# A change to a kernel

A Trainium2 kernel in raw Bass. Each change is traced through the code before it is run; then its result is given, and at the end why.

## The inputs

The reference program's inputs, by name, type and shape:

~~~text
L0_attn_x: float32 [4, 512, 256]
L0_attn_wq: float32 [256, 256]
L0_attn_wk: float32 [64, 256]
L0_attn_wv: float32 [64, 256]
L0_attn_wo: float32 [256, 256]
L0_ffn_SU_ug: float32 [256]
L0_ffn_SU_dp: float32 [1024]
L0_ffn_Wscale_ug: float32 [2048]
L0_ffn_Wscale_dp: float32 [256]
L0_ffn_W_up: float32 [1024, 256]
L0_ffn_W_gate: float32 [1024, 256]
L0_ffn_W_down: float32 [256, 1024]
L1_attn_weight_qkv: float32 [768, 256]
L1_attn_weight_out: float32 [256, 256]
L1_ffn_gate_weight: float32 [64, 256]
L1_ffn_e_score_correction_bias: float32 [64]
L1_ffn_gate_proj: float32 [64, 176, 256]
L1_ffn_up_proj: float32 [64, 176, 256]
L1_ffn_down_proj: float32 [64, 256, 176]
~~~

## The kernel

This version passes the check below. Parts that the changes do not touch are left out, as marked.

~~~python
import numpy as np
from contextlib import ExitStack
import concourse.bass as bass
from concourse import mybir
F32 = mybir.dt.float32
BF16 = mybir.dt.bfloat16
FP16 = mybir.dt.float16
U32 = mybir.dt.uint32
I32 = mybir.dt.int32
ALU = mybir.AluOpType
ACT = mybir.ActivationFunctionType
AX = mybir.AxisListType
P = 128
B, T, D = 4, 512, 256
TOK = B * T
NT = TOK // P
TPB = T // P
KD = D // P
# ... lines 19 to 33 left out
NE, TOPK, NG, TOPG = 64, 8, 8, 4
EPG = NE // NG
INTER1 = 176
HI1 = INTER1 // 2
RSCALE = 2.5
NBLK = (TOK * TOPK + NE * P) // P
BPN = 48
assert NBLK == TPB * BPN
NLOAD = NBLK + 4
ROW = D + NE
# ... lines 44 to 51 stand in the diff
def sbuf(ctx, nc, name, shape, dt=F32):
    return ctx.enter_context(nc.sbuf_tensor(name, shape, dt))
def psum(ctx, nc, name, shape, dt=F32):
    return ctx.enter_context(nc.psum_tensor(name, shape, dt))
def sems(ctx, nc, *names):
    return [ctx.enter_context(nc.semaphore(n)) for n in names]
def prime(eng, *semaphores):
    for s in semaphores:
        eng.sem_inc(s, 1)
def apart(eng, sem):
    eng.sem_inc(sem, 1)
class Chain:
    def __init__(self, eng, sem):
        self.eng, self.sem, self.base, self.n = eng, sem, 0, 0
    def did(self, ins):
        ins.then_inc(self.sem, 1)
        self.n += 1
    def last(self):
        self.eng.wait_ge(self.sem, self.base + self.n)
    def step(self, ins):
        self.did(ins)
        self.last()
    def enter(self, i, per):
        self.start = self.n
        self.base = i * per
    def leave(self, count, per):
        assert self.n - self.start == per, (self.n - self.start, per)
        self.base, self.n = 0, self.start + count * per
def layer0_dense(nc, t, x_sb, v_pad):
    ctx = ExitStack()
    with ctx:
        ident = sbuf(ctx, nc, "a_ident", [P, P])
# ... lines 84 to 111 left out
        sg = sbuf(ctx, nc, "a_sg", [P, 2, T])
        hT = sbuf(ctx, nc, "a_hT", [P, NI0, T])
        ps_gu = psum(ctx, nc, "a_ps_gu", [P, 4, 512])
# ... lines 115 to 117 left out
        (const_in, had_in, wgu_in, wd_in, wqkv_in, scale_in, dve_step, pool_step, had_ready, had_copied,
         down_had, down_copied, var_ready, std_ready, xn_ready, xT_ready, xT_copied,
         qkv_ready, qkv_copied, parts_ready, partsT_ready, partsT_copied, stored, gu_ready,
         silu_ready, h_ready, down_ready, added, w_ready, v_clear) = sems(
# ... lines 122 to 126 left out
        x_in = sems(ctx, nc, *(f"a_x_in{b}" for b in range(B)))
        block = ctx.enter_context(nc.Block())
        @block.sync
        def _(sp):
            prime(sp, stored)
            sp.dma_start(had[:, :, :], t["had"]).then_inc(had_in, 16)
            for m, name in enumerate(("w_gateT", "w_upT")):
                sp.dma_start(w_raw[:, :, m, :],
                             t[name].rearrange("(k p) i -> p k i", p=P)).then_inc(wgu_in, 16)
            sp.dma_start(wd_raw[:, :, :], t["w_downT"].rearrange("(j p) d -> p j d", p=P))\
              .then_inc(wd_in, 16)
            with sp.Fori(0, B) as n:
                sp.wait_ge(partsT_copied, 1 + (n + 1) * TPB)
                sp.dma_start(t["qk_parts"][bass.ds(n, 1)].rearrange("b m p s -> p (b m) s"),
                             stage[:, :, :]).then_inc(stored, 16)
            sp.wait_ge(stored, 1 + B * 16)
        @block.gpsimd
        def _(pool):
            pool.memset(v_pad[:, :, :, :], 0.0).then_inc(v_clear, 1)
            pool.wait_ge(v_clear, 1)
            pool.memset(v_pad[:, :, :, HD:HD + 1], 1.0).then_inc(v_clear, 1)
            ch = Chain(pool, pool_step)
            pool.wait_ge(down_copied, 1)
            src, dst = wd_a, wd_b
            for h in (1, 2, 4):
                a = src[:, :, :].rearrange("p (u r h) d -> p u r (h d)", r=2, h=h)
                o = dst[:, :, :].rearrange("p (u r h) d -> p u r (h d)", r=2, h=h)
                ch.did(nc.gpsimd.tensor_tensor(o[:, :, 0, :], a[:, :, 0, :], a[:, :, 1, :], ALU.add))
                ch.step(nc.gpsimd.tensor_tensor(o[:, :, 1, :], a[:, :, 0, :], a[:, :, 1, :], ALU.subtract))
                src, dst = dst, src
            pool.wait_ge(scale_in, 64)
            for j in range(NI0):
                ch.did(nc.gpsimd.tensor_scalar(dst[:, j, :], src[:, j, :], su_dp[:, j:j + 1], None,
                                               ALU.mult))
            ch.last()
            scale = ws_dp[:, :].rearrange("p (a d) -> p a d", a=1).to_broadcast([P, NI0, D])
            nc.gpsimd.tensor_tensor(w_down[:, :, :], dst[:, :, :], scale, ALU.mult).then_inc(w_ready, 1)
        @block.scalar
        def _(act):
# ... lines 166 to 173 left out
            for b in range(B):
                act.dma_start(x_sb[:, TPB * b:TPB * (b + 1), :],
                              t["x"][T * b:T * (b + 1), :].rearrange("(i p) d -> p i d", p=P))\
                   .then_inc(x_in[b], 16)
            act.dma_start(ident[:, :], t["ident"]).then_inc(const_in, 16)
# ... lines 179 to 184 left out
            for m in range(KD):
                for w in range(2):
                    for c in range(2):
                        s = (m * 2 + w) * 2 + c
                        act.wait_ge(had_ready, s + 1)
                        nc.scalar.activation(w_gu[:, m, w, c * 512:(c + 1) * 512], ps_gu[:, s % 4, :],
                                             ACT.Copy, scale=su_ug[:, m:m + 1]).then_inc(had_copied, 1)
# ... lines 192 to 194 left out
            nc.scalar.activation(wd_a[:, :, :].rearrange("p (c a) d -> p c (a d)", c=4),
                                 ps_gu[:, :, :], ACT.Copy).then_inc(down_copied, 1)
            act.wait_ge(v_clear, 2)
            with act.Fori(0, B) as n:
                act.wait_ge(gu_ready, 1 + n * NI0)
                for i in range(TPB):
                    act.wait_ge(xT_ready, 1 + n * TPB + i + 1)
                    nc.scalar.activation(xnT[:, :, i * P:(i + 1) * P],
                                         ps_x[:, i % 2, 0:D].rearrange("p (k c) -> p k c", k=KD),
                                         ACT.Copy).then_inc(xT_copied, 1)
                act.wait_ge(parts_ready, 1 + n * TPB * 2)
                for i in range(TPB):
                    act.wait_ge(qkv_ready, n * TPB + i + 1)
                    nc.scalar.activation(qk[:, i, :], ps_qkv[:, 0:QK], ACT.Copy).then_inc(qkv_copied, 1)
# ... lines 209 to 216 left out
                for i in range(NI0):
# ... lines 218 to 222 left out
                    nc.scalar.activation(sg[:, i % 2, :], ps_gu[:, 2 * (i % 2), :], ACT.Silu,
                                         scale=ws_ug[:, 1, i:i + 1]).then_inc(silu_ready, 1)
# ... lines 225 to 229 left out
        def _(dve):
# ... lines 231 to 244 left out
            PER = TPB * 10
            with dve.Fori(0, B) as n:
# ... lines 247 to 284 left out
                def gate(i):
                    dve.wait_ge(silu_ready, n * NI0 + i + 1)
                    if i == 0:
                        dve.wait_ge(down_ready, 1 + n * TPB)
                    nc.vector.scalar_tensor_tensor(hT[:, i, :], ps_gu[:, 2 * (i % 2) + 1, :],
                                                   ws_ug[:, 0, i:i + 1], sg[:, i % 2, :],
                                                   ALU.mult, ALU.mult).then_inc(h_ready, 1)
# ... lines 292 to 306 left out
        def _(pe):
# ... lines 308 to 381 left out
def layer0_attention(nc, t, v_pad, yn):
    ctx = ExitStack()
    with ctx:
        ident = sbuf(ctx, nc, "b_ident", [P, P])
# ... lines 386 to 401 left out
        ps_y = psum(ctx, nc, "b_ps_y", [P, 512])
# ... lines 403 to 410 left out
        block = ctx.enter_context(nc.Block())
# ... lines 412 to 416 left out
        def _(sp):
            sp.dma_start(mask[:, :], t["mask"]).then_inc(mask_in, 16)
            def load_k(b):
# ... lines 420 to 423 left out
                for i in range(NP_):
                    for j in range(NP_):
                        r = (i * NP_ + j) * HD
                        slot, row = ((6, 0), (7, 0), (7, 64))[j]
# ... lines 428 to 466 left out
        def _(act):
            prime(act, exp_done, y_copied)
            for b in range(B):
                with act.Fori(0, REP) as h:
                    hi = h + b * REP
                    def copy_y(G):
                        act.wait_ge(pv_done, 1 + hi * 2 + G + 1)
                        act.wait_ge(yT_ready, 1 + hi * 2)
                        nc.scalar.activation(y_raw[:, G, :], ps_y[:, :], ACT.Copy).then_inc(y_copied, 1)
                    act.wait_ge(pv_done, 1 + hi * 2)
                    for g in range(HKV):
                        gi = hi * HKV + g
                        for u in range(3):
                            act.wait_ge(st_ready, gi * 3 + u + 1)
                            n = UCOL[u + 1] - UCOL[u]
                            nc.scalar.activation(probs[:, g, UCOL[u]:UCOL[u + 1]], ps_e[:, u, 0:n],
                                                 ACT.Exp, scale=SCALE0).then_inc(exp_done, 1)
                        if g == 6:
                            copy_y(0)
                    copy_y(1)
        @block.vector
        def _(dve):
# ... lines 489 to 552 left out
        def _(pe):
            prime(pe, pv_done, yT_ready)
            for ph in range(B + 1):
# ... lines 556 to 630 left out
                if ph < B:
# ... lines 632 to 636 left out
                    nc.tensor.transpose(ps_t[:, 0, :], rowmax[:, :, :, :].rearrange("p g r a -> p (g r a)"),
                                        ident[:, :]).then_inc(mT_ready, 1)
def layer1_front(nc, t, x_sb, yn, qkv1, logits):
    ctx = ExitStack()
    with ctx:
        ident = sbuf(ctx, nc, "c_ident", [P, P])
# ... lines 643 to 648 left out
        xT = sbuf(ctx, nc, "c_xT", [P, 2, KD, P])
# ... lines 650 to 656 left out
        ps_xT = psum(ctx, nc, "c_ps_xT", [P, 512])
        ps_r = psum(ctx, nc, "c_ps_r", [P, 512])
        ps_qkv = psum(ctx, nc, "c_ps_qkv", [P, 2, 2, 512])
        (w_in, step, y_ready, yT_ready, yT_copied, o_ready, var_ready, std_ready, xn_ready,
         xn_stored, xT_ready, xT_copied, r_ready, r_copied, qkv_ready, qkv_copied, waits) = sems(
            ctx, nc, *("c_" + s for s in (
                "w_in step y_ready yT_ready yT_copied o_ready var_ready std_ready xn_ready "
                "xn_stored xT_ready xT_copied r_ready r_copied qkv_ready qkv_copied waits").split()))
        block = ctx.enter_context(nc.Block())
# ... lines 666 to 674 left out
        def _(sp):
            prime(sp, xn_stored)
            sp.dma_start(ident[:, :], t["ident"]).then_inc(w_in, 16)
            for w, name in ((w_o, "woT"), (w_r, "routerT"), (w_qkv, "w_qkv1T")):
                sp.dma_start(w[:, :, :], t[name].rearrange("(k p) i -> p k i", p=P)).then_inc(w_in, 16)
            def store(n, r, more):
                sp.wait_ge(xn_ready, n + 1)
                sp.dma_start(t["rows"][0:TOK].rearrange("(n p) d -> n p d", p=P)[bass.ds(n, 1), :, 0:D]
                             .rearrange("a p d -> p (a d)"), xn[:, r, :])\
                  .then_inc(xn_stored, 16)
            tiles(sp, store)
            sp.wait_ge(xn_stored, 1 + NT * 16)
        @block.gpsimd
        def _(pool):
            def copy(n, r, more):
                pool.wait_ge(yT_ready, 1 + (n + (r - 1) if r else n))
                nc.gpsimd.tensor_copy(y_cur[:, r, :], tile_of(yn, n)).then_inc(y_ready, 1)
            tiles(pool, copy)
        @block.scalar
        def _(act):
            prime(act, yT_copied, xT_copied, r_copied, qkv_copied)
            def copy_yT(n, r):
                act.wait_ge(yT_ready, 1 + n + 1)
                nc.scalar.activation(yT[:, r], ps_yT[:, 0:D].rearrange("p (k c) -> p k c", k=KD),
                                     ACT.Copy).then_inc(yT_copied, 1)
# ... lines 700 to 705 left out
            def tile(n, r, more):
                act.wait_ge(xT_ready, 1 + n + 1)
                nc.scalar.activation(xT[:, r], ps_xT[:, 0:D].rearrange("p (k c) -> p k c", k=KD),
                                     ACT.Copy).then_inc(xT_copied, 1)
# ... lines 710 to 714 left out
                nc.scalar.activation(tile_of(logits, n), ps_r[:, 0:NE], ACT.Copy).then_inc(r_copied, 1)
                act.wait_ge(qkv_ready, n + 1)
                nc.scalar.activation(tile_of(qkv1, n).rearrange("p (a c) -> p a c", a=2),
                                     ps_qkv[:, r, :, 0:384], ACT.Copy).then_inc(qkv_copied, 1)
            tiles(act, tile)
        @block.vector
        def _(dve):
            prime(dve, var_ready)
            ch = Chain(dve, step)
            def tile(n, r):
                dve.wait_ge(o_ready, n + 1)
                x = tile_of(x_sb, n)
                ch.step(nc.vector.tensor_tensor(x, x, ps_o[:, 0:D], ALU.add))
                apart(dve, waits)
                ch.step(nc.vector.bn_stats(stats[:, :], x))
                apart(dve, waits)
                ch.step(nc.vector.bn_aggr(mv[:, :], stats[:, :]))
                nc.vector.tensor_scalar(var[:, :], mv[:, 1:2], EPS, None, ALU.add).then_inc(var_ready, 1)
                dve.wait_ge(std_ready, n + 1)
                ch.step(nc.vector.reciprocal(rstd[:, :], std[:, :]))
                dve.wait_ge(xT_ready, 1 + (n - 1 if r else n))
                dve.wait_ge(xn_stored, 1 + ((n - 1 if r else n) * 16))
                nc.vector.tensor_scalar(xn[:, r, :], x, mv[:, 0:1], rstd[:, :],
                                        ALU.subtract, ALU.mult).then_inc(xn_ready, 1)
# ... lines 739 to 744 left out
        def _(pe):
            prime(pe, yT_ready, xT_ready)
            pe.wait_ge(w_in, 64)
            def transpose_y(n, r):
                pe.wait_ge(y_ready, n + 1)
                pe.wait_ge(yT_copied, 1 + n)
# ... lines 751 to 754 left out
            def output(n, r):
                pe.wait_ge(yT_copied, 1 + n + 1)
# ... lines 757 to 760 left out
                ins.then_inc(o_ready, 1)
# ... lines 762 to 764 left out
            def tile(n, r, more):
# ... lines 766 to 768 left out
                pe.wait_ge(xT_copied, 1 + n)
# ... lines 770 to 772 left out
                ins.then_inc(xT_ready, 1)
                if more == 2:
                    transpose_y(n + 2, r)
                pe.wait_ge(xT_copied, 1 + n + 1)
# ... lines 777 to 782 left out
                for c in range(2):
                    for k in range(KD):
                        ins = nc.tensor.matmul(ps_qkv[:, r, c, 0:384], xT[:, r, k, :],
                                               w_qkv[:, k, c * 384:(c + 1) * 384],
# ... lines 787 to 793 stand in the diff
        sums = sbuf(ctx, nc, "d_sums", [P, 2, P], BF16)
        order = sbuf(ctx, nc, "d_order", [P, 2, NG, NG])
        bias = sbuf(ctx, nc, "d_bias", [P, NE])
# ... lines 797 to 808 stand in the diff
        tb = sbuf(ctx, nc, "d_tb", [P, NT * NE])
        hi = sbuf(ctx, nc, "d_hi", [P, NT * NG, 4])
# ... lines 811 to 822 left out
        pos = sbuf(ctx, nc, "d_pos", [P, 2, NT * 8])
# ... lines 824 to 826 left out
        oh_b = sbuf(ctx, nc, "d_oh_b", [P, NOH, NLOAD], FP16)
        ps_cum = psum(ctx, nc, "d_ps_cum", [P, 2, 512])
        ps_tot = psum(ctx, nc, "d_ps_tot", [P, 512])
        ps_inv = psum(ctx, nc, "d_ps_inv", [P, 512])
        (bias_in, const_in, step, sig_done, sel_ready, cum_ready, pos_ready, oh_ready, oh_ready_pool, oh_used, be_ready, be_out,
         be_in, w_ready, w_out, zeroed, cleared) = sems(
            ctx, nc, *("d_" + s for s in (
# ... lines 834 to 846 stand in the diff
            sp.dma_start(sums[:, :, :], t["sums"]).then_inc(const_in, 16)
            sp.dma_start(order[:, :, :, :].rearrange("p a g h -> p (a g h)"),
                         t["order"].partition_broadcast(P)).then_inc(const_in, 16)
            sp.dma_start(tok_id[:, :], t["tok_id"]).then_inc(const_in, 16)
            sp.dma_start(iota[:, :], t["iota"].partition_broadcast(P)).then_inc(const_in, 16)
# ... lines 852 to 861 stand in the diff
            sp.wait_ge(be_ready, 1)
            sp.dma_start(t["blocks"].rearrange("(c p) -> p c", p=P), be_i[:, :],
# ... lines 864 to 867 left out
            sp.dma_start(block_expert[:, :], t["blocks"].rearrange("(a c) -> a c", a=1))\
              .then_inc(be_in, 16)
# ... lines 870 to 876 stand in the diff
            pool.wait_ge(const_in, 6 * 16)
            pool.wait_ge(pos_ready, 1)
            for j in range(POOL - 1, NT * 8, POOL):
                one_hots(pool, nc.gpsimd, j, oh_ready_pool)
        @block.scalar
        def _(act):
            nc.scalar.activation(sc[:, :, :], logits[:, :, :], ACT.Sigmoid).then_inc(sig_done, 1)
        @block.vector
        def _(dve):
            ch = Chain(dve, step)
            V = nc.vector
            def tt(out, a, b, op):
                ch.step(V.tensor_tensor(out, a, b, op))
# ... lines 890 to 916 left out
            for x, y in ((ta, 0), (tb, 1)):
                x4 = x[:, :].rearrange("p (n g) -> p n g", g=NG * NG)
# ... lines 919 to 938 left out
            tt(w[:, :, :], sc[:, :, :], sel[:, :, :], ALU.mult)
            ch.step(V.tensor_reduce(wsum[:, :], w[:, :, :], AX.X, ALU.add))
            ch.step(V.tensor_scalar(wsum[:, :], wsum[:, :], 1e-20, None, ALU.add))
            ch.step(V.reciprocal(wsum[:, :], wsum[:, :]))
            ch.step(V.tensor_scalar(wsum[:, :], wsum[:, :], RSCALE, None, ALU.mult))
# ... lines 944 to 949 stand in the diff
            ch.step(V.tensor_scalar(nb[:, 0, :], nb[:, 0, :], -2.0 ** 23, 1.0, ALU.add, ALU.max))
            src = 0
            for k in range(6):
                a, b = nb[:, src, :], nb[:, 1 + k % 2, :]
                ch.did(V.tensor_copy(b[:, 0:1 << k], a[:, 0:1 << k]))
# ... lines 955 to 974 left out
            ch.did(V.tensor_scalar(pos_i[:, 0, :], slot_i[:, :], P - 1, None, ALU.bitwise_and))
            ch.step(V.tensor_scalar(pos_i[:, 1, :], slot_i[:, :], 7, None, ALU.logical_shift_right))
            V.tensor_copy(pos[:, :, :], pos_i[:, :, :]).then_inc(pos_ready, 1)
            dve.wait_ge(pos_ready, 1)
            for j in range(NT * 8):
# ... lines 980 to 988 stand in the diff
            pe.wait_ge(const_in, 6 * 16)
            pe.wait_ge(sel_ready, 1)
            half = NT // 2
            for a in range(2):
                nc.tensor.matmul(ps_cum[:, a, :], sums[:, 0, :],
                                 selb[:, a * half:(a + 1) * half, :].rearrange("p n e -> p (n e)"),
                                 start=True, stop=False, skip_group_check=True)
                last = (a + 1) * half - 1
# ... lines 997 to 1007 left out
            for j in range(NT * 8):
                if j % POOL == POOL - 1:
                    pe.wait_ge(oh_ready_pool, 2 * (j // POOL + 1))
                else:
# ... lines 1012 to 1021 stand in the diff
        w_o = sbuf(ctx, nc, "e_w_o", [P, KD, D])
# ... lines 1023 to 1034 stand in the diff
        e1 = sbuf(ctx, nc, "e_e1", [P, PAIRS, H1])
        mx = sbuf(ctx, nc, "e_mx", [P, H1])
        y1 = sbuf(ctx, nc, "e_y1", [P, D])
        yT = sbuf(ctx, nc, "e_yT", [P, KD, P])
        ps_xT = psum(ctx, nc, "e_ps_xT", [P, 512])
        ps_gu = psum(ctx, nc, "e_ps_gu", [P, 2, 512])
        ps_hT = psum(ctx, nc, "e_ps_hT", [P, 512])
        ps_y = psum(ctx, nc, "e_ps_y", [P, 512])
        ps_yT = psum(ctx, nc, "e_ps_yT", [P, 512])
# ... lines 1044 to 1072 stand in the diff
            sp.dma_start(iota[:, :], t["iota_f"].partition_broadcast(P)).then_inc(const_in, 16)
            sp.dma_start(w_o[:, :, :], t["wo1T"].rearrange("(k p) i -> p k i", p=P))\
              .then_inc(const_in, 16)
            def landed(e):
                sp.wait_ge(w_in[e % NW], (e // NW + 1) * 32)
                sp.sem_inc(w_ready, 1)
            for e in range(NE):
# ... lines 1080 to 1086 stand in the diff
                             t["e_down"][e].rearrange("p k d -> p (k d)")).then_inc(w_in[s], 16)
                if e:
                    landed(e - 1)
# ... lines 1090 to 1182 stand in the diff
                if k == 1:
                    ch.step(V.tensor_reduce(s.rearrange("p m h -> p (m h)"),
                                            prod[:, 0:m, :].rearrange("p m (h d) -> p (m h) d", d=DH1),
                                            AX.X, ALU.add))
# ... lines 1187 to 1200 left out
                if k == 7:
                    ch.step(V.tensor_tensor(
# ... lines 1203 to 1205 left out
                        .to_broadcast([P, m, H1, DH1]), ALU.mult))
                if k == 8:
                    V.tensor_reduce(y1[:, :], prod[:, 0:m, :].rearrange("p m d -> p d m"),
# ... lines 1209 to 1282 stand in the diff
                        ins = nc.tensor.transpose(ps_yT[:, a * P:(a + 1) * P],
                                                  y1[:, a * P:(a + 1) * P], ident[:, :])
                    ins.then_inc(yT_ready, 1)
                if k == 10:
                    pe.wait_ge(yT_copied, n * B + l + 1)
                    for a in range(KD):
# ... lines 1289 to 1328 stand in the diff
    with ctx:
        x_sb = sbuf(ctx, nc, "x_sb", [P, NT, D])
        yn = sbuf(ctx, nc, "yn", [P, NT, D])
        with nc.sbuf_tensor("v_pad", [P, NT, HKV, VW], F32) as v_pad:
            layer0_dense(nc, t, x_sb, v_pad)
# ... lines 1334 to 1346 stand in the diff
    h = np.array([[1.0]])
    while h.shape[0] < P:
        h = np.block([[h, h], [h, -h]])
    c["had"] = np.stack([h / 16, -h / 16, h / 32], axis=1).astype(np.float32)
    c["ident"] = np.eye(P, dtype=np.float32)
    causal = np.where(np.arange(P)[None, :] > np.arange(P)[:, None], -3e38, 0.0)
    c["mask"] = np.concatenate([np.zeros((P, T - P)), causal], axis=1).astype(np.float32)
    c["causal"] = causal.T.astype(np.dtype("bfloat16"))
    before = np.arange(P)[:, None] < np.arange(P)[None, :]
    c["sums"] = np.stack([before, np.ones((P, P))], axis=1).astype(np.dtype("bfloat16"))
# ... lines 1357 to 1364 stand in the diff
    pad = np.zeros((2, SROWS - MROW, T))
    pad[1, 0:NP_] = 1.0
    c["pad"] = pad.astype(np.dtype("bfloat16"))
    c["identb"] = np.eye(P).astype(np.dtype("bfloat16"))
    theta = (1.0 / 10000.0 ** (np.arange(0, HD, 2, dtype=np.float32) / HD)).astype(np.float32)
# ... lines 1370 to 1408 left out
~~~

## The check

Each version is built for the chip and then run in the instruction-level simulator with its race detector on. The run must end, and the outputs must be finite and agree with the reference within bounds. A version can fail by a data race, a semaphore race, a deadlock, NaN or inf, wrong values, a read of memory that it has not written, or a refusal by the build. The simulator fills memory that was never written with NaN and refuses most reads of bytes that still belong to an earlier tile.

## Change 1, to the kernel above

~~~diff
--- before.py
+++ after.py
@@ -44,8 +44,7 @@
 SCRATCH = {
     "qk_parts": ((B, NP_ * 2 + 2, P, T), BF16),
     "rows": ((TOK + P, ROW), F32),
-    "sums_a": ((TOK + P, D), F32),
-    "sums_b": ((TOK + P, D), F32),
+    "y8": ((TOK * TOPK + NLOAD * P, D), F32),
     "blocks": ((2 * P,), I32),
     "blocks_f": ((2 * P,), F32),
 }
@@ -787,7 +786,7 @@
                                                start=(k == 0), stop=(k == KD - 1))
                 ins.then_inc(qkv_ready, 1)
             tiles(pe, tile)
-def layer1_routing(nc, t, logits, block_expert, expert_f, inv, last):
+def layer1_routing(nc, t, logits, block_expert, expert_f, inv, dst, last):
     ctx = ExitStack()
     with ctx:
         NOH, POOL = 10, 5
@@ -797,12 +796,17 @@
         tok_id = sbuf(ctx, nc, "d_tok_id", [P, NT])
         iota = sbuf(ctx, nc, "d_iota", [P, NLOAD], FP16)
         blk_id = sbuf(ctx, nc, "d_blk_id", [P, 2])
-        pad_id = sbuf(ctx, nc, "d_pad_id", [P, 1])
-        zeros = sbuf(ctx, nc, "d_zeros", [P, TOK * D // P])
+        pad_id = sbuf(ctx, nc, "d_pad_id", [P, 2])
+        zeros = sbuf(ctx, nc, "d_zeros", [P, ROW])
         val = sbuf(ctx, nc, "d_val", [P, NT, NE])
         v8 = sbuf(ctx, nc, "d_v8", [P, NT, 8])
         w = sbuf(ctx, nc, "d_w", [P, NT, NE])
         is_pad = sbuf(ctx, nc, "d_is_pad", [P, NLOAD])
+        code = sbuf(ctx, nc, "d_code", [P, NLOAD])
+        token = sbuf(ctx, nc, "d_token", [P, NLOAD], I32)
+        rank = sbuf(ctx, nc, "d_rank", [P, NLOAD], I32)
+        row = sbuf(ctx, nc, "d_row", [P, NLOAD])
+        pad_row = sbuf(ctx, nc, "d_pad_row", [P, NLOAD])
         sc = sbuf(ctx, nc, "d_sc", [P, NT, NE])
         s4 = sbuf(ctx, nc, "d_s4", [P, NT, NE])
         ta = sbuf(ctx, nc, "d_ta", [P, NT * NE])
@@ -834,13 +838,16 @@
                 "bias_in const_in step sig_done sel_ready cum_ready pos_ready oh_ready oh_ready_pool oh_used be_ready be_out "
                 "be_in w_ready w_out zeroed cleared").split()))
         block = ctx.enter_context(nc.Block())
+        def slot_code(j):
+            i, k = j // 8, j % 8
+            return 2.0 ** (2 * k + i // (NT // 2) - 7)
         def one_hots(eng, E, j, ready):
             if j >= NOH:
                 eng.wait_ge(oh_used, j - NOH + 1)
             E.tensor_scalar(oh_p[:, j % NOH, :], iota[:, 0:P], pos[:, 0, j:j + 1],
                             tok_id[:, j // 8:j // 8 + 1], ALU.is_equal, ALU.mult).then_inc(ready, 1)
-            E.tensor_scalar(oh_b[:, j % NOH, :], iota[:, :], pos[:, 1, j:j + 1], None,
-                            ALU.is_equal).then_inc(ready, 1)
+            E.tensor_scalar(oh_b[:, j % NOH, :], iota[:, :], pos[:, 1, j:j + 1], slot_code(j),
+                            ALU.is_equal, ALU.mult).then_inc(ready, 1)
         @block.sync
         def _(sp):
             sp.dma_start(bias[:, :], t["router_bias"].partition_broadcast(P)).then_inc(bias_in, 16)
@@ -852,10 +859,7 @@
             sp.dma_start(blk_id[:, :], t["blk_id"]).then_inc(const_in, 16)
             sp.dma_start(pad_id[:, :], t["pad_id"]).then_inc(const_in, 16)
             sp.wait_ge(zeroed, 1)
-            for name in ("sums_a", "sums_b"):
-                sp.dma_start(t[name][0:TOK].rearrange("(p a) d -> p (a d)", p=P), zeros[:, :])\
-                  .then_inc(cleared, 16)
-            sp.dma_start(t["rows"][TOK:TOK + P, :], zeros[:, 0:ROW]).then_inc(cleared, 16)
+            sp.dma_start(t["rows"][TOK:TOK + P, :], zeros[:, :]).then_inc(cleared, 16)
             sp.wait_ge(w_ready, 1)
             sp.dma_start(t["rows"][0:TOK, D:ROW].rearrange("(n p) e -> p n e", p=P), w[:, :, :])\
               .then_inc(w_out, 16)
@@ -870,7 +874,7 @@
             sp.dma_start(expert_f[:, :], t["blocks_f"].partition_broadcast(P)).then_inc(be_in, 16)
             sp.wait_ge(be_in, 32)
             sp.wait_ge(w_out, 16)
-            sp.wait_ge(cleared, 48)
+            sp.wait_ge(cleared, 16)
         @block.gpsimd
         def _(pool):
             pool.memset(zeros[:, :], 0.0).then_inc(zeroed, 1)
@@ -944,6 +948,7 @@
             V.tensor_tensor(w[:, :, :], w[:, :, :],
                             wsum[:, :].rearrange("p (n a) -> p n a", a=1).to_broadcast([P, NT, NE]),
                             ALU.mult).then_inc(w_ready, 1)
+            ch.did(V.tensor_scalar(pad_row[:, :], iota[:, :], float(P), pad_id[:, 1:2], ALU.mult, ALU.add))
             dve.wait_ge(cum_ready, 1)
             ch.step(V.tensor_scalar(nb[:, 0, :], ps_tot[:, 0:NE], (P - 1) / 2, 1.0 / P, ALU.add, ALU.mult))
             ch.step(V.tensor_scalar(nb[:, 0, :], nb[:, 0, :], 2.0 ** 23, None, ALU.add))
@@ -980,9 +985,18 @@
                 if j % POOL != POOL - 1:
                     one_hots(dve, V, j, oh_ready)
             dve.wait_ge(oh_used, NT * 8)
-            ch.step(V.tensor_scalar(is_pad[:, :], ps_inv[:, 0:NLOAD], 0.0, pad_id[:, :],
-                                    ALU.is_equal, ALU.mult))
-            ch.step(V.scalar_tensor_tensor(inv[:, :], ps_inv[:, 0:NLOAD], -1.0, is_pad[:, :],
+            ch.did(V.tensor_scalar(is_pad[:, :], ps_inv[:, 0:NLOAD], 0.0, None, ALU.is_equal))
+            ch.step(V.tensor_copy(code[:, :], ps_inv[:, 0:NLOAD]))
+            bits = code[:, :].bitcast(I32)
+            ch.did(V.tensor_scalar(token[:, :], bits, 13, 2 * 1024 - 1,
+                                   ALU.logical_shift_right, ALU.bitwise_and))
+            ch.did(V.tensor_scalar(rank[:, :], bits, 24, None, ALU.logical_shift_right))
+            ch.step(V.tensor_tensor(pad_row[:, :], pad_row[:, :], is_pad[:, :], ALU.mult))
+            ch.did(V.scalar_tensor_tensor(inv[:, :], is_pad[:, :], pad_id[:, 0:1], token[:, :],
+                                          ALU.mult, ALU.add))
+            ch.step(V.scalar_tensor_tensor(row[:, :], token[:, :], float(TOPK), rank[:, :],
+                                           ALU.mult, ALU.add))
+            ch.step(V.scalar_tensor_tensor(dst[:, :], row[:, :], -60.0, pad_row[:, :],
                                            ALU.add, ALU.add))
         @block.tensor
         def _(pe):
@@ -1012,10 +1026,10 @@
                     pe.wait_ge(oh_ready, 2 * (j - j // POOL + 1))
                 nc.tensor.matmul(ps_inv[:, 0:NLOAD], oh_p[:, j % NOH, :], oh_b[:, j % NOH, :],
                                  start=(j == 0), stop=(j == NT * 8 - 1)).then_inc(oh_used, 1)
-def layer1_experts(nc, t, x_sb, qkv1, block_expert, expert_f, inv, last):
+def layer1_experts(nc, t, x_sb, qkv1, block_expert, expert_f, inv, dst, last):
     ctx = ExitStack()
     with ctx:
-        NS, NW, NY = 4, 8, 4
+        NS, NW, NY, NQ = 6, 8, 4, 4
         PAIRS = B * (B + 1) // 2
         ident = sbuf(ctx, nc, "e_ident", [P, P])
         iota = sbuf(ctx, nc, "e_iota", [P, NE])
@@ -1023,12 +1037,12 @@
         w_gu = sbuf(ctx, nc, "e_w_gu", [P, NW, KD, 2 * INTER1])
         w_d = sbuf(ctx, nc, "e_w_d", [HI1, NW, 2, D])
         x = sbuf(ctx, nc, "e_x", [P, NS, ROW])
-        xT = sbuf(ctx, nc, "e_xT", [P, KD, P])
+        xT = sbuf(ctx, nc, "e_xT", [P, 2, KD * P])
         pick = sbuf(ctx, nc, "e_pick", [P, NE])
-        weight = sbuf(ctx, nc, "e_weight", [P, 2])
-        sg = sbuf(ctx, nc, "e_sg", [P, INTER1])
-        h = sbuf(ctx, nc, "e_h", [P, INTER1])
-        hT = sbuf(ctx, nc, "e_hT", [HI1, 2, P])
+        weight = sbuf(ctx, nc, "e_weight", [P, NQ])
+        sg = sbuf(ctx, nc, "e_sg", [P, 2, INTER1])
+        h = sbuf(ctx, nc, "e_h", [P, 2, INTER1])
+        hT = sbuf(ctx, nc, "e_hT", [HI1, 2, 2 * P])
         y = sbuf(ctx, nc, "e_y", [P, NY, D])
         prod = sbuf(ctx, nc, "e_prod", [P, B, D])
         s1 = sbuf(ctx, nc, "e_s1", [P, PAIRS, H1])
@@ -1044,29 +1058,23 @@
         ps_o = psum(ctx, nc, "e_ps_o", [P, 512])
         (const_in, w_ready, xT_ready, xT_copied, weighed, gu_ready, silu_ready, h_ready, hT_ready,
          hT_copied, y_ready, y_copied, waits, step, s_ready, e_ready, y1_ready, yT_ready,
-         yT_copied, o_ready, cleared) = sems(
+         yT_copied, o_ready) = sems(
             ctx, nc, *("e_" + s for s in (
                 "const_in w_ready xT_ready xT_copied weighed gu_ready silu_ready h_ready hT_ready "
                 "hT_copied y_ready y_copied waits step s_ready e_ready y1_ready yT_ready "
-                "yT_copied o_ready cleared").split()))
+                "yT_copied o_ready").split()))
         x_in = sems(ctx, nc, *(f"e_x_in{i}" for i in range(NS)))
         w_in = sems(ctx, nc, *(f"e_w_in{i}" for i in range(NW)))
-        added = sems(ctx, nc, "e_added0", "e_added1")
+        y_out = sems(ctx, nc, *(f"e_y_out{i}" for i in range(NY)))
         block = ctx.enter_context(nc.Block())
-        def part(c):
-            x = c - 1
+        def part(j):
+            n, x = divmod(j, BPN)
             if x < 4 * B:
-                return x // 4, x % 4
+                return n, x // 4, x % 4
             x -= 4 * B + 1
             if x < 0:
-                return B - 1, 5
-            return (x // 7, 6 + x % 7) if x < 7 * B else (0, None)
-        def steps(eng, body):
-            with eng.Fori(0, TPB) as n:
-                for c in range(1, BPN + 1):
-                    body(n, n * BPN + c, c)
-        def use(n, c, of):
-            return n * (BPN // of) + c // of
+                return n, B - 1, 5
+            return (n, x // 7, 6 + x % 7) if x < 7 * B else (n, 0, None)
         @block.sync
         def _(sp):
             sp.dma_start(ident[:, :], t["ident"]).then_inc(const_in, 16)
@@ -1080,7 +1088,7 @@
                 s = e % NW
                 if e >= NW:
                     blocks = sp.value_load(last[0:1, e - NW:e - NW + 1], min_val=1, max_val=NBLK)
-                    sp.wait_ge(y_ready, 1 + blocks)
+                    sp.wait_ge(y_ready, blocks)
                 sp.dma_start(w_gu[:, s].rearrange("p k i -> p (k i)"),
                              t["e_gu"][e].rearrange("p k i -> p (k i)")).then_inc(w_in[s], 16)
                 sp.dma_start(w_d[:, s].rearrange("p k d -> p (k d)"),
@@ -1090,93 +1098,85 @@
             landed(NE - 1)
         @block.gpsimd
         def _(pool):
-            pool.memset(y[:, 0, :], 0.0).then_inc(cleared, 1)
-            pool.wait_ge(cleared, 1)
-            for a in range(2):
-                for r in (0, P // 2):
-                    pool.dma_start(t[("sums_a", "sums_b")[a]][TOK + r:TOK + r + P // 2, :],
-                                   y[r:r + P // 2, 0, :]).then_inc(added[a], 16)
             def gather(j):
                 pool.indirect_dma_start(x[:, j % NS, :], None, t["rows"],
                                         bass.IndirectOffsetOnAxis(inv[:, j:j + 1], 0))\
                     .then_inc(x_in[j % NS], 16)
             for j in range(NS):
                 gather(j)
-            for j in range(1, NBLK + 1):
-                if j + NS - 1 < NLOAD - 2:
-                    pool.wait_ge(xT_ready, j)
-                    pool.wait_ge(weighed, j)
+            for j in range(NBLK):
+                pool.wait_ge(y_copied, j + 1)
+                pool.indirect_dma_start(t["y8"], bass.IndirectOffsetOnAxis(dst[:, j:j + 1], 0),
+                                        y[:, j % NY, :], None).then_inc(y_out[j % NY], 16)
+                if j + NS < NBLK:
+                    pool.wait_ge(xT_ready, j + 1)
+                    pool.wait_ge(weighed, j + 1)
                     apart(pool, waits)
-                    gather(j + NS - 1)
-                a = (j - 1) % 2
-                pool.wait_ge(y_copied, 1 + j)
-                pool.wait_ge(added[a], 32 + (j - 1) // 2 * 16)
-                apart(pool, waits)
-                pool.indirect_dma_start(t[("sums_a", "sums_b")[a]],
-                                        bass.IndirectOffsetOnAxis(inv[:, j - 1:j], 0),
-                                        y[:, (j - 1) % NY, :], None, compute_op=ALU.add)\
-                    .then_inc(added[a], 16)
-            for a in range(2):
-                pool.wait_ge(added[a], 32 + NBLK // 2 * 16)
-            for s in range(NS):
-                pool.wait_ge(x_in[s], (NLOAD - 2 - s + NS - 1) // NS * 16)
+                    gather(j + NS)
+            for b in range(NY):
+                pool.wait_ge(y_out[b], NBLK // NY * 16)
         @block.scalar
         def _(act):
-            prime(act, y_copied)
-            def silu(j, c):
+            def silu(j):
                 act.wait_ge(gu_ready, j + 1)
-                act.wait_ge(h_ready, j)
-                nc.scalar.activation(sg[:, :], ps_gu[:, c % 2, 0:INTER1], ACT.Silu)\
+                if j >= 2:
+                    act.wait_ge(h_ready, j - 1)
+                nc.scalar.activation(sg[:, j % 2, :], ps_gu[:, j % 2, 0:INTER1], ACT.Silu)\
                   .then_inc(silu_ready, 1)
-            silu(0, 0)
-            def step(n, j, c):
-                l, k = part(c)
+            def copy_y(j):
+                act.wait_ge(y_ready, j + 1)
+                act.wait_ge(weighed, j + 1)
+                if j >= NY:
+                    act.wait_ge(y_out[j % NY], j // NY * 16)
+                nc.scalar.activation(y[:, j % NY, :], ps_y[:, 0:D], ACT.Copy,
+                                     scale=weight[:, j % NQ:j % NQ + 1]).then_inc(y_copied, 1)
+            for j in range(NBLK + 2):
+                n, l, k = part(j) if j < NBLK else (0, 0, None)
+                if j < NBLK:
+                    silu(j)
                 if k == 10:
                     act.wait_ge(yT_ready, n * B + l + 1)
                     nc.scalar.activation(yT[:, :, :], ps_yT[:, 0:D].rearrange("p (k c) -> p k c", k=KD),
                                          ACT.Copy).then_inc(yT_copied, 1)
-                silu(j, c)
-                a = (c - 1) % 2
-                act.wait_ge(y_ready, 1 + j)
-                act.wait_ge(weighed, j)
-                act.wait_ge(added[a], 16 + use(n, c - 1, 2) * 16)
-                nc.scalar.activation(y[:, (c - 1) % NY, :], ps_y[:, 0:D], ACT.Copy, scale=weight[:, a:a + 1])\
-                  .then_inc(y_copied, 1)
                 if k == 5:
                     act.wait_ge(s_ready, n * B + B)
                     nc.scalar.activation(e1[:, :, :], s1[:, :, :], ACT.Exp,
                                          scale=SCALE1).then_inc(e_ready, 1)
-            steps(act, step)
+                if j >= 2:
+                    copy_y(j - 2)
         @block.vector
         def _(dve):
-            prime(dve, hT_copied)
             V = nc.vector
             ch = Chain(dve, step)
-            def copy_x(j, c):
+            def copy_x(j):
                 dve.wait_ge(xT_ready, j + 1)
-                V.tensor_copy(xT[:, :, :].rearrange("p k c -> p (k c)"), ps_xT[:, 0:D])\
-                 .then_inc(xT_copied, 1)
-            def weigh(j, c):
-                V.scalar_tensor_tensor(pick[:, :], iota[:, :], expert_f[:, bass.ds(j, 1)],
-                                       x[:, c % NS, D:ROW], ALU.is_equal, ALU.mult,
-                                       accum_out=weight[:, c % 2:c % 2 + 1]).then_inc(weighed, 1)
-            def gate(j, c):
+                V.tensor_copy(xT[:, j % 2, :], ps_xT[:, 0:D]).then_inc(xT_copied, 1)
+            def weigh(j):
+                if j >= NQ:
+                    dve.wait_ge(y_copied, j - NQ + 1)
+                if j:
+                    dve.wait_ge(weighed, j)
+                V.scalar_tensor_tensor(pick[:, :], iota[:, :], expert_f[:, j:j + 1],
+                                       x[:, j % NS, D:ROW], ALU.is_equal, ALU.mult,
+                                       accum_out=weight[:, j % NQ:j % NQ + 1]).then_inc(weighed, 1)
+            def gate(j):
                 dve.wait_ge(silu_ready, j + 1)
-                dve.wait_ge(hT_ready, j)
-                V.tensor_tensor(h[:, :], sg[:, :], ps_gu[:, c % 2, INTER1:2 * INTER1],
+                if j >= 2:
+                    dve.wait_ge(hT_ready, j - 1)
+                V.tensor_tensor(h[:, j % 2, :], sg[:, j % 2, :], ps_gu[:, j % 2, INTER1:2 * INTER1],
                                 ALU.mult).then_inc(h_ready, 1)
             def copy_h(j):
                 dve.wait_ge(hT_ready, j + 1)
-                dve.wait_ge(y_ready, 1 + j)
-                V.tensor_copy(hT[:, :, :].rearrange("p k c -> p (k c)"), ps_hT[0:HI1, 0:2 * P])\
-                 .then_inc(hT_copied, 1)
+                if j >= 2:
+                    dve.wait_ge(y_ready, j - 1)
+                V.tensor_copy(hT[:, j % 2, :], ps_hT[0:HI1, 0:2 * P]).then_inc(hT_copied, 1)
             def attention(n, l, k):
                 i = n * B + l
                 m = l + 1
                 s, e = (x[:, l * m // 2:l * m // 2 + m, :] for x in (s1, e1))
                 def cols(a, b, c):
                     x4 = qkv1[:, :, c * D:(c + 1) * D].rearrange("p (l n) d -> p l n d", n=TPB)
-                    return x4[:, a:b, bass.ds(n, 1), :].rearrange("p l n d -> p l (n d)")
+                    return x4[:, a:b, n, :]
                 if k == 0:
                     ch.step(V.tensor_tensor(prod[:, 0:m, :], cols(l, l + 1, 0).to_broadcast([P, m, D]),
                                             cols(0, m, 1), ALU.mult))
@@ -1209,74 +1209,76 @@
                                     AX.X, ALU.add).then_inc(y1_ready, 1)
                 if k == 11:
                     dve.wait_ge(o_ready, i + 1)
-                    o = x_sb[:, :, :].rearrange("p (l n) d -> p l n d", n=TPB)
-                    o = o[:, l, bass.ds(n, 1), :].rearrange("p n d -> p (n d)")
+                    o = x_sb[:, :, :].rearrange("p (l n) d -> p l n d", n=TPB)[:, l, n, :]
                     ch.step(V.tensor_tensor(o, o, ps_o[:, 0:D], ALU.add))
-            copy_x(0, 0)
-            weigh(0, 0)
-            gate(0, 0)
-            copy_x(1, 1)
-            PER = B * 8
-            with dve.Fori(0, TPB) as n:
-                ch.enter(n, PER)
-                for c in range(1, BPN + 1):
-                    j = n * BPN + c
+            copy_x(0)
+            weigh(0)
+            for j in range(NBLK + 1):
+                if j + 1 < NBLK:
+                    copy_x(j + 1)
+                if j >= 1:
                     copy_h(j - 1)
-                    gate(j, c)
-                    copy_x(j + 1, c + 1)
-                    dve.wait_ge(weighed, j)
-                    dve.wait_ge(y_copied, 1 + j - 1)
-                    weigh(j, c)
-                    attention(n, *part(c))
-                ch.leave(TPB, PER)
+                if j < NBLK:
+                    gate(j)
+                if j + 1 < NBLK:
+                    weigh(j + 1)
+                if j < NBLK:
+                    attention(*part(j))
         @block.tensor
         def _(pe):
-            prime(pe, y_ready)
             pe.wait_ge(const_in, 48)
-            def transpose_x(n, j, c):
-                pe.wait_ge(x_in[c % NS], (use(n, c, NS) + 1) * 16)
-                pe.wait_ge(xT_copied, j)
+            def transpose_x(j):
+                pe.wait_ge(x_in[j % NS], (j // NS + 1) * 16)
+                if j:
+                    pe.wait_ge(xT_copied, j)
                 for k in range(KD):
                     ins = nc.tensor.transpose(ps_xT[:, k * P:(k + 1) * P],
-                                              x[:, c % NS, k * P:(k + 1) * P], ident[:, :])
+                                              x[:, j % NS, k * P:(k + 1) * P], ident[:, :])
                 ins.then_inc(xT_ready, 1)
             def expert_of(j):
-                return pe.value_load(block_expert[0:1, bass.ds(j, 1)], min_val=0, max_val=NE - 1)
-            def gate_up(j, c, expert):
+                return pe.value_load(block_expert[0:1, j:j + 1], min_val=0, max_val=NE - 1)
+            def gate_up(j, expert):
                 pe.wait_ge(xT_copied, j + 1)
                 pe.wait_ge(w_ready, expert + 1)
                 for k in range(KD):
                     ins = nc.tensor.matmul(
-                        ps_gu[:, c % 2, 0:2 * INTER1], xT[:, k, :],
+                        ps_gu[:, j % 2, 0:2 * INTER1], xT[:, j % 2, k * P:(k + 1) * P],
                         w_gu[:, bass.ds(expert & (NW - 1), 1), k, :].rearrange("p a i -> p (a i)"),
                         start=(k == 0), stop=(k == KD - 1))
                 ins.then_inc(gu_ready, 1)
             def transpose_h(j):
                 pe.wait_ge(h_ready, j + 1)
-                pe.wait_ge(hT_copied, 1 + j)
+                if j:
+                    pe.wait_ge(hT_copied, j)
                 for k in range(2):
                     ins = nc.tensor.transpose(ps_hT[0:HI1, k * P:(k + 1) * P],
-                                              h[:, k * HI1:(k + 1) * HI1], ident[:, :])
+                                              h[:, j % 2, k * HI1:(k + 1) * HI1], ident[:, :])
                 ins.then_inc(hT_ready, 1)
             def down(j, expert):
-                pe.wait_ge(hT_copied, 1 + j + 1)
-                pe.wait_ge(y_copied, 1 + j)
+                pe.wait_ge(hT_copied, j + 1)
+                if j:
+                    pe.wait_ge(y_copied, j)
                 for k in range(2):
                     ins = nc.tensor.matmul(
-                        ps_y[:, 0:D], hT[:, k, :],
+                        ps_y[:, 0:D], hT[:, j % 2, k * P:(k + 1) * P],
                         w_d[:, bass.ds(expert & (NW - 1), 1), k, :].rearrange("p a d -> p (a d)"),
                         start=(k == 0), stop=(k == 1))
                 ins.then_inc(y_ready, 1)
-            transpose_x(0, 0, 0)
-            gate_up(0, 0, expert_of(0))
-            transpose_x(0, 1, 1)
-            def step(n, j, c, before):
-                expert = expert_of(j)
-                transpose_h(j - 1)
-                gate_up(j, c, expert)
-                transpose_x(n, j + 1, c + 1)
-                down(j - 1, before)
-                l, k = part(c)
+            transpose_x(0)
+            now, before, oldest = expert_of(0), None, None
+            for j in range(NBLK + 2):
+                after = None
+                if j < NBLK:
+                    gate_up(j, now)
+                if j + 1 < NBLK:
+                    after = expert_of(j + 1)
+                    transpose_x(j + 1)
+                if 1 <= j <= NBLK:
+                    transpose_h(j - 1)
+                if j >= 2:
+                    down(j - 2, oldest)
+                now, before, oldest = after, now, before
+                n, l, k = part(j) if j < NBLK else (0, 0, None)
                 if k == 9:
                     pe.wait_ge(y1_ready, n * B + l + 1)
                     for a in range(KD):
@@ -1289,40 +1291,38 @@
                         ins = nc.tensor.matmul(ps_o[:, 0:D], yT[:, a, :], w_o[:, a, :],
                                                start=(a == 0), stop=(a == KD - 1))
                     ins.then_inc(o_ready, 1)
-                return expert
-            with pe.Fori(0, TPB) as n:
-                expert = expert_of(n * BPN)
-                for c in range(1, BPN + 1):
-                    expert = step(n, n * BPN + c, c, expert)
 def layer1_combine(nc, t, x_sb):
     ctx = ExitStack()
     with ctx:
-        sums = [sbuf(ctx, nc, f"f_sums_{s}", [P, NT, D]) for s in "ab"]
+        NB = 8
+        y8 = sbuf(ctx, nc, "f_y8", [P, NB, TOPK, D])
+        total = sbuf(ctx, nc, "f_total", [P, NT, D])
         step, ready, stored = sems(ctx, nc, "f_step", "f_ready", "f_stored")
-        sums_in = sems(ctx, nc, *(f"f_sums_in{b}" for b in range(B)))
+        y_in = sems(ctx, nc, *(f"f_y_in{b}" for b in range(NB)))
         block = ctx.enter_context(nc.Block())
-        def part(x, b):
-            return x[b * T:(b + 1) * T, :].rearrange("(i p) d -> p i d", p=P)
         @block.sync
         def _(sp):
-            for b in range(B):
-                for x, name in zip(sums, ("sums_a", "sums_b")):
-                    sp.dma_start(x[:, b * TPB:(b + 1) * TPB, :], part(t[name], b))\
-                      .then_inc(sums_in[b], 16)
-            for b in range(B):
-                sp.wait_ge(ready, b + 1)
-                sp.dma_start(part(t["out"], b), sums[0][:, b * TPB:(b + 1) * TPB, :])\
-                  .then_inc(stored, 16)
-            sp.wait_ge(stored, B * 16)
+            for i in range(NT):
+                b = i % NB
+                if i >= NB:
+                    sp.wait_ge(step, i - NB + 1)
+                sp.dma_start(y8[:, b].rearrange("p k d -> p (k d)"),
+                             t["y8"][i * P * TOPK:(i + 1) * P * TOPK].rearrange("(p k) d -> p (k d)", k=TOPK))\
+                  .then_inc(y_in[b], 16)
+        @block.scalar
+        def _(act):
+            for i in range(NT):
+                act.wait_ge(ready, i + 1)
+                act.dma_start(t["out"][i * P:(i + 1) * P, :], total[:, i, :]).then_inc(stored, 16)
+            act.wait_ge(stored, NT * 16)
         @block.vector
         def _(dve):
-            for b in range(B):
-                a = slice(b * TPB, (b + 1) * TPB)
-                dve.wait_ge(sums_in[b], 32)
-                nc.vector.tensor_tensor(sums[0][:, a, :], sums[0][:, a, :], sums[1][:, a, :], ALU.add)\
-                  .then_inc(step, 1)
-                dve.wait_ge(step, b + 1)
-                nc.vector.tensor_tensor(sums[0][:, a, :], sums[0][:, a, :], x_sb[:, a, :], ALU.add)\
+            for i in range(NT):
+                dve.wait_ge(y_in[i % NB], (i // NB + 1) * 16)
+                nc.vector.tensor_reduce(total[:, i, :], y8[:, i % NB].rearrange("p k d -> p d k"),
+                                        AX.X, ALU.add).then_inc(step, 1)
+                dve.wait_ge(step, i + 1)
+                nc.vector.tensor_tensor(total[:, i, :], total[:, i, :], x_sb[:, i, :], ALU.add)\
                   .then_inc(ready, 1)
 def kernel_program(nc, t):
     ctx = ExitStack()
@@ -1334,13 +1334,14 @@
             layer0_attention(nc, t, v_pad, yn)
         qkv1 = sbuf(ctx, nc, "qkv1", [P, NT, 3 * D])
         inv = sbuf(ctx, nc, "inv", [P, NLOAD], U32)
+        dst = sbuf(ctx, nc, "dst", [P, NLOAD], U32)
         block_expert = sbuf(ctx, nc, "block_expert", [1, 2 * P], I32)
         expert_f = sbuf(ctx, nc, "expert_f", [P, 2 * P])
         last = sbuf(ctx, nc, "last", [1, NE], I32)
         with nc.sbuf_tensor("logits", [P, NT, NE], F32) as logits:
             layer1_front(nc, t, x_sb, yn, qkv1, logits)
-            layer1_routing(nc, t, logits, block_expert, expert_f, inv, last)
-        layer1_experts(nc, t, x_sb, qkv1, block_expert, expert_f, inv, last)
+            layer1_routing(nc, t, logits, block_expert, expert_f, inv, dst, last)
+        layer1_experts(nc, t, x_sb, qkv1, block_expert, expert_f, inv, dst, last)
         layer1_combine(nc, t, x_sb)
 def constants():
     c = {}
@@ -1357,8 +1358,9 @@
     g = np.arange(NG)
     c["order"] = np.stack([g[None, :] < g[:, None], g[None, :] > g[:, None]])\
         .astype(np.float32).reshape(-1)
-    c["tok_id"] = (1 + np.arange(P)[:, None] + P * np.arange(NT)[None, :]).astype(np.float32)
-    c["pad_id"] = (1 + TOK + np.arange(P)[:, None]).astype(np.float32)
+    c["tok_id"] = (1 + (np.arange(P)[:, None] + P * (np.arange(NT)[None, :] % (NT // 2))) / 1024.0)\
+        .astype(np.float32)
+    c["pad_id"] = (np.arange(P)[:, None] + np.array([TOK, TOK * TOPK + 60])).astype(np.float32)
     c["iota_f"] = np.arange(NE).astype(np.float32)
     c["blk_id"] = (np.arange(P)[:, None] + P * np.arange(2)[None, :]).astype(np.float32)
     c["iota"] = np.arange(NLOAD).astype(np.float16)
~~~

### Trace

1. The hunks in order.
 - SCRATCH: `sums_a` and `sums_b` become `y8`, 16384 + 196*128 = 41472 rows of 256.
 - Routing buffers: `pad_id` [P,2], `zeros` [P,320], new `code`, `token`, `rank`, `row`, `pad_row`, and a `dst` argument.
 - `one_hots`: `oh_b` is scaled by `slot_code(j)`.
 - sync: one clear of `rows`, `cleared` 48 to 16.
 - vector: `pad_row` precomputed; the tail decodes bits into `inv` and `dst`.
 - Experts: NS 4 to 6, NQ 4; `xT`, `sg`, `h`, `hT` two-deep; `y_out` replaces `added`; all Fori loops unrolled; `down` one trip later.
 - Combine: loads 8 rows per token, reduces, adds `x_sb`, stores from ACT.
 - Program and constants: `dst` allocated; `tok_id` and `pad_id` redefined.

2. Encoding. `tok_id` = 1 + (p + 128*(i%8))/1024 has a 10-bit fraction. `slot_code` = 2^(2k + i//8 - 7) runs from 2^-7 to 2^8, normal in FP16. The declaration of `oh_p` is left out; the old values reached 2048, which already needed such precision. Each slot receives one nonzero product, so ps_inv is exact. Exponent field = 120 + 2k + a. Shift by 13 with mask 2047 gives a*1024 + fraction = 128*i + p, the token. Shift by 24 gives 60 + k. For i=9, k=3, p=5: exponent 127, fraction 133, token 1157 = 9*128+5, rank 63. The decode is right.

3. Pads: code is 0, so token = rank = 0. `inv` = 2048 + p, a zero row. `dst` = 0 - 60 + 128*j + 16384 + 60 + p, for example 16384 + 24448 + 127 = 40959 at j=191, inside 41472. Real `dst` = 8*token + k, unique. All values stay exact in fp32. Could token 0 look like a pad? Its code is at least 2^-7, so no.

4. Order in the tail. `is_pad` is a `did`, then `ch.step` on `code` waits for both. `token`, `rank` and the `pad_row` product are closed by the next step, so `inv` and `row` read finished data; `dst` reads `row` after its step. `pad_row` is first written before `wait_ge(cum_ready, 1)`, and many later steps cover it. Its reads of `iota` and `pad_id` need `const_in`; DVE's wait for it is in omitted lines. The fp32 `code` is viewed as I32 under shift and AND only: the Trainium skill's DVE scalar and raw-bit page says such ops pass raw bits. PSUM is read by DVE only, once `oh_used` reaches 128.

5. Clearing: is `y8` ever read unwritten? Combine reads rows 0..16383, and every (token, k) has one slot in the 192 blocks. `zeros` matches `rows[TOK:TOK+P,:]`, 320 columns, and `cleared` 16 is that one DMA.

6. Steady state of trip j. PE: gate_up(j), transpose_x(j+1), transpose_h(j-1), down(j-2). DVE: copy_x(j+1), copy_h(j-1), gate(j), weigh(j+1). ACT: silu(j), copy_y(j-2).
 - ps_gu bank j%2: gate_up(j) follows transpose_h(j-2), which waited `h_ready` j-1, hence gate(j-2), which itself followed silu(j-2).
 - ps_xT: transpose_x(j+1) waits `xT_copied` j+1.
 - xT slot: copy_x(j+1) waits `xT_ready` j+2, from a transpose behind gate_up(j). The skill's TensorE page says matmuls start and complete in program order, so gate_up(j-1) has finished.
 - sg: silu(j) waits `h_ready` j-1. h: gate(j) waits `hT_ready` j-1.
 - ps_hT: transpose_h(j-1) waits `hT_copied` j-1. hT: copy_h(j-1) waits `y_ready` j-2, which is down(j-3).
 - ps_y: down(j-2) waits `y_copied` j-2, which is copy_y(j-3).

7. Is there a cycle? Trip 0: gate_up(0) needs copy_x(0), transpose_x(1) follows, copy_x(1) runs, gate(0) needs silu(0). Trip 2: down(0) needs copy_h(0), issued in DVE trip 1. Trip 100: down(98) needs copy_y(97), in ACT trip 99, which needs down(97) of PE trip 99. All edges point backward. End: DVE trip 192 does copy_h(191), PE trip 193 does down(191), ACT trip 193 does copy_y(191), giving `y_copied` 192.

8. Experts and weights. The rotation gives down(0) `oldest` = expert 0 at trip 2. SP waits `y_ready` >= last[e-8]; the old prime and its 1 are both gone. Every expert has at least one block (`ALU.max` with 1.0 on `nb`). Loading expert e+1 for landed(e) needs last[e-7], at most about j-6, while PE before gate_up(j) has issued j-2 downs. No cycle, and the weights of the delayed down stay protected.

9. Gather and scatter. gather(j+6) waits `xT_ready` and `weighed` j+1, so slot j%6 is free. Pool's earlier `y_copied` j+1 needs PE trip j+2, which wants x(j+3), already fetched. copy_y(j) waits `y_out[j%4]` >= (j//4)*16: at j=4, 16. Slot reuse of each semaphore follows its full count. `weight` slot: weigh(j+1) waits `y_copied` j-2, exactly copy_y(j-3). Final waits are 48*16 each.

10. Scatters j and j+1 into `y8` are unordered. The rows are distinct and nothing accumulates, so no bytes clash, unless a checker treats the tensor as one range; nothing printed shows that.

11. Attention. part(j) for j%48 = 0..15 gives l,k; 16 gives k=5; 17..44 gives k 6..12. PE k=9 needs y1 from the previous DVE trip; ACT k=10 follows silu(j); PE k=10 waits for it; DVE k=11 is a trip later. `e1` waits `s_ready`. ps_o is rewritten seven trips later, after DVE's k=11 step. Indexing with plain n keeps shapes [P,m,D] and [P,D].

12. Registers: 192 `value_load` calls on PE instead of 49 with three alive at once. The allocator is not shown.

13. Space: experts grow about 6 KiB with roughly 140 KiB in use; combine holds 64 + 16 KiB beside about 85 KiB. Both are far below 208 KiB. PSUM stays at 7 banks.

14. Combine: load i>=8 waits `step` i-7, the reduce of i-8; the add waits `step` i+1; ACT stores after `ready`. Row (i*128+p)*8+k matches `dst`.

15. No fault follows from the printed lines. The riskiest new access is the scatter through `dst` into `y8`, closed by the distinct 8*token+k rows and `wait_ge(y_out[b], NBLK // NY * 16)`. Residual risk lies with a coarse race check or a register limit. The forecast is a pass.

Verdict before the run: it passes the check (chance of passing: 77 in 100).

### Result

The version passed the check. It also gave the right result on a Trainium2 chip.

## Why change 1 passed

A near version failed with a data race:

~~~text
RaceCondition: Single-core race (core 0)
WRITE(y8) without proper synchronization with prior op WRITE(y8) that updates e_y_out2 to 96, but this WRITE only waited on e_y_out2 >= 80. Both are SDMA packets (numbered per (queue, engine) ring, over the whole run, in the order their producers registered them): prior is packet #50 on SWDGE queue 0 (qPoolDynamic) engine 8; current is packet #52 on SWDGE queue 0 (qPoolDynamic) engine 8: same ring (engine 8), but no packet from #50 up to (not including) #52 carries DMB or WB, and a bit on the later packet itself orders nothing before it. Remedy: DMB or WB on the earlier packet (or one between  [cut]
[cut]
~~~

From that version to this one (the hunks that bear on the fault; 2 others are left out):

~~~diff
--- before.py
+++ after.py
@@ -42,9 +42,8 @@
 NLOAD = NBLK + 4
 ROW = D + NE
-PAD0 = 8
 SCRATCH = {
     "qk_parts": ((B, NP_ * 2 + 2, P, T), BF16),
-    "rows": ((TOK + PAD0 + P, ROW), F32),
-    "y8": (((TOK + PAD0 + P) * TOPK, D), F32),
+    "rows": ((TOK + P, ROW), F32),
+    "y8": ((TOK * TOPK + NLOAD * P, D), F32),
     "blocks": ((2 * P,), I32),
     "blocks_f": ((2 * P,), F32),
@@ -798,5 +797,5 @@
         iota = sbuf(ctx, nc, "d_iota", [P, NLOAD], FP16)
         blk_id = sbuf(ctx, nc, "d_blk_id", [P, 2])
-        pad_id = sbuf(ctx, nc, "d_pad_id", [P, 1])
+        pad_id = sbuf(ctx, nc, "d_pad_id", [P, 2])
         zeros = sbuf(ctx, nc, "d_zeros", [P, ROW])
         val = sbuf(ctx, nc, "d_val", [P, NT, NE])
@@ -807,5 +806,6 @@
         token = sbuf(ctx, nc, "d_token", [P, NLOAD], I32)
         rank = sbuf(ctx, nc, "d_rank", [P, NLOAD], I32)
-        inv_f = sbuf(ctx, nc, "d_inv_f", [P, NLOAD])
+        row = sbuf(ctx, nc, "d_row", [P, NLOAD])
+        pad_row = sbuf(ctx, nc, "d_pad_row", [P, NLOAD])
         sc = sbuf(ctx, nc, "d_sc", [P, NT, NE])
         s4 = sbuf(ctx, nc, "d_s4", [P, NT, NE])
@@ -950,4 +949,5 @@
                             wsum[:, :].rearrange("p (n a) -> p n a", a=1).to_broadcast([P, NT, NE]),
                             ALU.mult).then_inc(w_ready, 1)
+            ch.did(V.tensor_scalar(pad_row[:, :], iota[:, :], float(P), pad_id[:, 1:2], ALU.mult, ALU.add))
             dve.wait_ge(cum_ready, 1)
             ch.step(V.tensor_scalar(nb[:, 0, :], ps_tot[:, 0:NE], (P - 1) / 2, 1.0 / P, ALU.add, ALU.mult))
@@ -986,15 +986,17 @@
                     one_hots(dve, V, j, oh_ready)
             dve.wait_ge(oh_used, NT * 8)
-            ch.did(V.tensor_scalar(is_pad[:, :], ps_inv[:, 0:NLOAD], 0.0, pad_id[:, :],
-                                   ALU.is_equal, ALU.mult))
+            ch.did(V.tensor_scalar(is_pad[:, :], ps_inv[:, 0:NLOAD], 0.0, None, ALU.is_equal))
             ch.step(V.tensor_copy(code[:, :], ps_inv[:, 0:NLOAD]))
             bits = code[:, :].bitcast(I32)
             ch.did(V.tensor_scalar(token[:, :], bits, 13, 2 * 1024 - 1,
                                    ALU.logical_shift_right, ALU.bitwise_and))
-            ch.step(V.tensor_scalar(rank[:, :], bits, 24, None, ALU.logical_shift_right))
-            tt(inv_f[:, :], token[:, :], is_pad[:, :], ALU.add)
-            ch.did(V.tensor_copy(inv[:, :], inv_f[:, :]))
-            ch.step(V.tensor_scalar(inv_f[:, :], inv_f[:, :], float(TOPK), -60.0, ALU.mult, ALU.add))
-            ch.step(V.tensor_tensor(dst[:, :], inv_f[:, :], rank[:, :], ALU.add))
+            ch.did(V.tensor_scalar(rank[:, :], bits, 24, None, ALU.logical_shift_right))
+            ch.step(V.tensor_tensor(pad_row[:, :], pad_row[:, :], is_pad[:, :], ALU.mult))
+            ch.did(V.scalar_tensor_tensor(inv[:, :], is_pad[:, :], pad_id[:, 0:1], token[:, :],
+                                          ALU.mult, ALU.add))
+            ch.step(V.scalar_tensor_tensor(row[:, :], token[:, :], float(TOPK), rank[:, :],
+                                           ALU.mult, ALU.add))
+            ch.step(V.scalar_tensor_tensor(dst[:, :], row[:, :], -60.0, pad_row[:, :],
+                                           ALU.add, ALU.add))
         @block.tensor
         def _(pe):
@@ -1359,5 +1361,5 @@
     c["tok_id"] = (1 + (np.arange(P)[:, None] + P * (np.arange(NT)[None, :] % (NT // 2))) / 1024.0)\
         .astype(np.float32)
-    c["pad_id"] = (TOK + PAD0 + np.arange(P)[:, None]).astype(np.float32)
+    c["pad_id"] = (np.arange(P)[:, None] + np.array([TOK, TOK * TOPK + 60])).astype(np.float32)
     c["iota_f"] = np.arange(NE).astype(np.float32)
     c["blk_id"] = (np.arange(P)[:, None] + P * np.arange(2)[None, :]).astype(np.float32)
~~~

The riskiest place is the scatter of pad slots through `dst` into `y8`. Pool waits for `y_copied`, not for earlier scatters, before issuing the next. `copy_y` waits only for the use of the same `y` slot four blocks back. Neighbouring scatters are therefore unordered and must name different rows.

Real slots go to 8*token+k, which is unique. Pad slots get their row from `pad_row`, built with `iota[:, :], float(P), pad_id[:, 1:2]`. The result is 16384 + 128*j + p, distinct for every block j and partition p, and above the rows that combine reads.

The near version computed `dst` from `inv_f` and `rank`, which is 0 for a pad: (2056 + p)*8 - 60 = 16388 + 8p, with no block number. Two blocks with a pad in the same partition wrote the same row.

The message reports this as WRITE(y8) against WRITE(y8). The prior write raises `e_y_out2` to 96, the sixth use of that slot, so block 22. The later write had waited only for 80, which fits one of blocks 23 to 25 (likely; the message does not name it).

The deciding rule is in the DMA skill page and the message: two DMA writes to the same bytes on one queue are not ordered by it. The distinct rows come from the code.

The trace in hindsight. The forecast was right. Steps 3 and 10 decided it: pad rows carry the block number, and unordered scatters are safe because rows differ. Step 12 is false twice. "instead of 49": the old printed code has 1 + 1 + 48 = 50 `value_load` call sites on PE. "three alive at once": at `down`, `after`, `now`, `before` and `oldest` are four. Neither changes the verdict. The result settles step 10's doubt about a checker that treats `y8` as one range, and step 12's register doubt. Step 4 rested on an unseen DVE wait for `const_in`, step 2 on the unseen `oh_p` declaration, and step 8 on the unseen code that fills `last`.

To carry over. When accumulating scatters become plain scatters that overlap in flight, compute the destination row of padding slots for two different blocks as well as of real ones: it has to differ between blocks in flight together (here by including the block number), or the writes need an order, such as a completion wait.
